# Row-tiled half-block transposes on the tensor engine for the adjacency, mirrored-row and product-output transposes

A Trainium2 kernel in raw Bass, reviewed for correctness before it was run.

## The reference

~~~python
import numpy as np
import jax
import jax.numpy as jnp
def _softmax(x, axis=-1):
    return jax.nn.softmax(x, axis=axis)
def _gelu(x):
    return jax.nn.gelu(x, approximate=True)
def _silu(x):
    return jax.nn.silu(x)
def _sigmoid(x):
    return jax.nn.sigmoid(x)
def _layernorm(x, axis=-1, eps=1e-05):
    m = jnp.mean(x, axis=axis, keepdims=True)
    v = jnp.var(x, axis=axis, keepdims=True)
    return (x - m) / jnp.sqrt(v + eps)
def _scatter_add(tgt, idx, src, axis=0):
    return tgt.at[idx].add(src)
def _segment_sum(src, seg, n):
    return jax.ops.segment_sum(src, seg, n)
kernel_name = 'mk_adj_resnorm_d1_adj_r2_8ff179'
def setup_inputs(seed: int=0):
    np.random.seed(seed)
    _w = jnp.asarray
    def _rec_inputs():
        import jax
        import jax.numpy as jnp
        _gk = jax.random.key(seed)
        x = -0.000929 + 1 * jax.random.normal(jax.random.fold_in(_gk, 1), (8, 2048, 64), jnp.float32)
        _w = (1.0 + jnp.arange(2048, dtype=jnp.float32)) ** (-0.5)
        _w = _w / _w.mean()
        _pij = jnp.clip(0.00390625 * _w[:, None] * _w[None, :], 0.0, 1.0)
        _a = jax.random.uniform(jax.random.fold_in(_gk, 2), (8, 2048, 2048)) < _pij
        _a = jnp.logical_or(_a, jnp.eye(2048, dtype=bool))
        _af = _a.astype(jnp.float32)
        _af = _af * jax.random.uniform(jax.random.fold_in(_gk, 3), (8, 2048, 2048), jnp.float32, 0.05, 1)
        adj = _af
        return (x, adj)
    x, adj = _rec_inputs()
    def _L0_gnn_setup():
        import jax, jax.numpy as jnp
        import numpy as np
        B, N, C, R = (4, 2048, 64, 16)
        EPS = 1e-12
        key = jax.random.key(seed)
        k_x, k_w, k_u = jax.random.split(key, 3)
        x = jax.random.normal(k_x, (B, N, C), dtype=jnp.float32)
        W = jax.random.uniform(k_w, (B, N, N), dtype=jnp.float32)
        U = 0.01 * jax.random.normal(k_u, (N, R), dtype=jnp.float32)
        w_scale = jnp.asarray(1.0, dtype=jnp.float32)
        return {'x': x, 'W': W, 'U': U, 'w_scale': w_scale}
    _L0_gnn_all = _L0_gnn_setup()
    _L0_gnn_in = {k: v for k, v in _L0_gnn_all.items() if k in ('U', 'w_scale')}
    del _L0_gnn_all
    return {'x': x, 'adj': adj, 'L0_gnn_U': _L0_gnn_in['U'], 'L0_gnn_w_scale': _L0_gnn_in['w_scale']}
def reference(x, adj, L0_gnn_U, L0_gnn_w_scale):
    import jax
    import jax.numpy as jnp
    def _L0_gnn_ref(x, W, U, w_scale):
        import jax, jax.numpy as jnp
        import numpy as np
        B, N, C, R = (4, 2048, 64, 16)
        EPS = 1e-12
        Ws = 0.5 * (W + jnp.swapaxes(W, -1, -2))
        A = jax.nn.sigmoid(U @ U.T)
        K = Ws * A[None, :, :]
        deg = jnp.maximum(K.sum(axis=-1), EPS)
        d = jax.lax.rsqrt(deg)
        K = K * d[:, :, None] * d[:, None, :]
        return w_scale * jnp.einsum('bnm,bmc->bnc', K, x)
    x = _layernorm(x + _L0_gnn_ref(x, adj, L0_gnn_U, L0_gnn_w_scale), axis=-1)
    return x
_drawn_inputs = setup_inputs
def setup_inputs(seed=0):
    import zlib
    import numpy as np
    out = dict(_drawn_inputs(seed))
    spreads = {}
    factors = {'L0_gnn_U': 64.0}
    for name, (base, spread) in spreads.items():
        noise = np.random.default_rng([zlib.crc32(name.encode()), seed]).standard_normal(out[name].shape)
        drawn = base * np.exp(spread * noise) if base else spread * noise
        out[name] = jnp.asarray(drawn.astype(out[name].dtype))
    for name, factor in factors.items():
        out[name] = (out[name] * factor).astype(out[name].dtype)
    return out
~~~

## The kernel before

This version passed the check below.

~~~python
from contextlib import ExitStack
import numpy as np
import concourse.bass as bass
from concourse import mybir
ALU = mybir.AluOpType
ACT = mybir.ActivationFunctionType
F32 = mybir.dt.float32
F32R = mybir.dt.float32r
AX_X = mybir.AxisListType.X
P = 128
G = 4
UW = G * P
DEG_EPS = 1e-12
LN_EPS = 1e-5
STEPS = [(0, 0), (1, 0), (1, 1), (2, 0), (3, 0), (2, 1), (3, 1), (3, 2), (2, 2), (3, 3)]
FIRST_LOADS = [u for i, j in STEPS for u in (((j, i), (i, j)) if i != j else ((i, j),))]
Z_GROUPS = [(0, G, 4), (G, 2 * G, 6), (2 * G, 3 * G, 8), (3 * G, 4 * G, 9)]
NZ = len(Z_GROUPS)
PAIRS = [((0, 0), (0, 1)), ((0, 2), (0, 3)), ((1, 0), (1, 1)), ((1, 2), (1, 3)),
         ((2, 0), (2, 1)), ((3, 0), (3, 1)), ((2, 2), (2, 3)), ((3, 2), (3, 3))]
PAIR_OF = {u: q for q, pair in enumerate(PAIRS) for u in pair}
Z_OF_PAIR = {0: 0, 2: 1, 4: 2, 5: 3}
LAST_PAIR_OF_Z = [1, 3, 6, 7]
LAST_PAIR_OF_BANK = [5, 7]
LOADS = [(0, 1), (0, 0)] + [u for pair in PAIRS[1:] for u in pair]
def lower_width(step, r):
    i, j = STEPS[step]
    return UW if i != j else P * (r + 1)
def upper_rows(step):
    return G if STEPS[step][0] != STEPS[step][1] else G - 1
LOWER = [(s, r) for s in range(len(STEPS)) for r in range(G)]
UPPER = [(s, r) for s in range(len(STEPS)) for r in range(upper_rows(s))]
NL, NU, NQ = len(LOWER), len(UPPER), len(PAIRS)
TW_RING, KT_RING = 4, 2
UPPERS_TO = [sum(upper_rows(t) for t in range(s + 1)) for s in range(len(STEPS))]
A_AT = [sum(lower_width(*g) for g in LOWER[:n]) for n in range(NL + 1)]
UPPER_LAG = 2
PRODUCT_ROWS = [29, 29, 31, 31, 37, 37, 37, 37, 41, 41, 41, 41, 45, 45, 45, 45, 45, 45, 48, 48, 48, 48, 48, 48, 53, 53, 57, 57, 62, 62, 62, 64]
DEG_ROWS = [25, 34, 40, 43]
Z_ROWS = [26, 37, 43, 45]
KEEP_ROW = 61
SCALE_ROW = 51
COPY_ROWS = [58, 65]
Y_ROWS = [64, 67]
Y_SCALE_ROWS = [64, 67]
ADD_ROWS = [71, 72, 73, 74]
MEAN_ROW = 76
CENTER_ROWS = [76, 77, 78, 79]
SQUARE_ROW = 80
VAR_ROW = 82
DIVIDE_ROWS = [86, 87, 88, 89]
STORE_PAIR = 6
LN_PARTS = 4
X_AFTER = 9
GATES = 3
OWN = sum(row < NL for row in PRODUCT_ROWS[G - 1::G])
def upper_row_of(s, r):
    return (s + 1) * G + r + UPPER_LAG
def gates_before(row):
    return min(NL, 1 + GATES * row // 2) if row else 0
def due(row, lag, clock):
    return clock == NL * lag + row
LAST_PAIRS = [n for n in PAIRS[OWN:] if n[0][1] == 0] + [n for n in PAIRS[OWN:] if n[0][1] != 0]
LAST_BANK0 = sum(n[0][1] == 0 for n in PAIRS[OWN:])
LAST_Y_CHUNK = 2
def kernel_body(nc, x, adj, u, w_scale, out):
    B, N, C = x.shape
    R = u.shape[1]
    NC = N // P
    NU_SIDE = N // UW
    assert N == NU_SIDE * UW and 2 * C == P and 4 * R <= P and NU_SIDE == 4
    with ExitStack() as ctx:
        def sb(name, shape, dt=F32, scope=ctx):
            return scope.enter_context(nc.sbuf_tensor(name, shape, dt))
        def sem(name):
            return ctx.enter_context(nc.semaphore(name))
        with ExitStack() as early:
            ut_a = sb("ut_a", [P, N], F32R, early)
            ut_b = sb("ut_b", [P, N], F32R, early)
            stack_a = sb("stack_a", [P, NC, P], F32, early)
            stack_b = sb("stack_b", [P, NC, P], F32, early)
        place = [(2, 2), (3, 3), (3, 2), (2, 3)]
        place += [n for n in FIRST_LOADS if n not in place]
        K = {n: sb(f"k_{n[0]}{n[1]}", [P, G, UW]) for n in place}
        A = sb("gate", [P, A_AT[NL]])
        xt = sb("xt", [P, NC, C])
        x_keep = sb("x_keep", [P, NC, C])
        z = sb("z", [P, NC, C])
        h = sb("h", [P, NC, C])
        y_sb = sb("y_sb", [P, 2, UW])
        ident = sb("ident", [P, P])
        deg_parts = sb("deg_parts", [P, NC, 5])
        deg = sb("deg", [P, NC])
        d = sb("d", [P, NC])
        f = sb("f", [P, NC])
        minus_half = sb("minus_half", [P, NC])
        mean = sb("mean", [P, NC])
        var = sb("var", [P, NC])
        rstd = sb("rstd", [P, NC])
        ws = sb("ws", [P, 1])
        u_sb = h[:, :, :].rearrange("p n c -> p (n c)")[:, 0:NC * R].rearrange("p (n r) -> p n r", n=NC)
        tw = ctx.enter_context(nc.psum_tensor("tw", [P, TW_RING, UW], F32))
        kt = ctx.enter_context(nc.psum_tensor("kt", [P, KT_RING, UW], F32))
        yp = ctx.enter_context(nc.psum_tensor("yp", [P, 2, UW], F32))
        tw_bank = [g % TW_RING for g in range(NL)]
        assert NL % TW_RING == 0 and NU % KT_RING == 0
        def h_last(k):
            return K[(1, 0)][:, k, :].rearrange("p (n c) -> p n c", c=C)
        loaded = {n: sem(f"loaded_{n[0]}{n[1]}") for n in LOADS}
        h_moved, ws_loaded, x_loaded = sem("h_moved"), sem("ws_loaded"), sem("x_loaded")
        x_kept = sem("x_kept")
        const_ready, ident_ready = sem("const_ready"), sem("ident_ready")
        high_ready, stack_ready = sem("high_ready"), sem("stack_ready")
        ut_done, ut_copied = sem("ut_done"), sem("ut_copied")
        uu_done, gate_ready = sem("uu_done"), sem("gate_ready")
        tw_done, sum_done, lower_done = sem("tw_done"), sem("sum_done"), sem("lower_done")
        kt_done, upper_done = sem("kt_done"), sem("upper_done")
        deg_summed, deg_ready, d_ready, z_ready = sem("deg_summed"), sem("deg_ready"), sem("d_ready"), sem("z_ready")
        prod_done, y_copied, yt_done = sem("prod_done"), sem("y_copied"), sem("yt_done")
        f_ready, y_scaled, h_ready = sem("f_ready"), sem("y_scaled"), sem("h_ready")
        h_summed, mean_ready, centered, squared = sem("h_summed"), sem("mean_ready"), sem("centered"), sem("squared")
        sq_summed, var_ready, rstd_ready, normed = sem("sq_summed"), sem("var_ready"), sem("rstd_ready"), sem("normed")
        UT_BANKS = [(yp, 0), (yp, 1), (tw, 0), (tw, 1), (tw, 2), (tw, 3), (kt, 0), (kt, 1)]
        first_unit = {m: min(q for q, pair in enumerate(PAIRS) for n in pair if n[1] == m) for m in range(NU_SIDE)}
        last_unit = {m: max(q for q, pair in enumerate(PAIRS) for n in pair if n[1] == m) for m in range(NU_SIDE)}
        def rows_of(t, b):
            return t[b, :, :].rearrange("(n p) c -> p n c", p=P)
        def per_row(v, n0, n1):
            return v[:, n0:n1].unsqueeze(2).broadcast_to([P, n1 - n0, C])
        block = ctx.enter_context(nc.Block())
        @block.sync
        def _(sp):
            def load_unit(b, n):
                i, j = n
                src = adj[b, i * UW:(i + 1) * UW, j * UW:(j + 1) * UW].rearrange("(g p) m -> p g m", p=P)
                sp.dma_start(K[n][:, :, :], src).then_inc(loaded[n], 16)
            sp.dma_start(u_sb, u.rearrange("(n p) r -> p n r", p=P)).then_inc(h_moved, 16)
            for k, n in enumerate(FIRST_LOADS):
                if k == X_AFTER:
                    sp.dma_start(xt[:, :, :], rows_of(x, 0)).then_inc(x_loaded, 16)
                if n in ((3, 2), (2, 3)):
                    sp.wait_ge(ut_done, 8)
                if n in ((2, 2), (3, 3)):
                    sp.wait_ge(uu_done, NL)
                load_unit(0, n)
            def load_pair(b, q):
                sp.wait_ge(prod_done, b * NQ + (q + 1 - NQ))
                for n in (LOADS[0:2] if q == 0 else PAIRS[q]):
                    load_unit(b, n)
            def store(b):
                sp.wait_ge(normed, LN_PARTS * (b + 1))
                sp.dma_start(rows_of(out, b), h[:, :, :]).then_inc(h_moved, 16)
            for q in range(NQ):
                load_pair(1, q)
            with sp.Fori(2, B) as b:
                for q in range(NQ):
                    load_pair(b, q)
                    if q == STORE_PAIR:
                        store(b - 2)
            store(B - 2)
            for k in range(2):
                sp.wait_ge(normed, LN_PARTS * (B - 1) + (k + 1))
                sp.dma_start(rows_of(out, B - 1)[:, 8 * k:8 * k + 8, :], h_last(k)).then_inc(h_moved, 16)
            sp.wait_ge(h_moved, 16 * (B + 2))
        @block.gpsimd
        def _(pool):
            nc.gpsimd.memset(ident[:, :], 0.0).then_inc(const_ready, 1)
            pool.wait_ge(const_ready, 1)
            nc.gpsimd.affine_select(out=ident[:, :], in_=ident[:, :], compare_op=ALU.not_equal, fill=1.0,
                                    base=0, pattern=[[-1, P]], channel_multiplier=1).then_inc(ident_ready, 1)
            nc.gpsimd.memset(minus_half[:, :], -0.5).then_inc(const_ready, 1)
            pool.wait_ge(const_ready, 2)
            def part(k):
                return slice(k * NC // LN_PARTS, (k + 1) * NC // LN_PARTS)
            def add_x(b, k):
                if k == 0:
                    pool.wait_ge(x_kept, b + 1)
                pool.wait_ge(y_scaled, 2 * b + (2 * k // LN_PARTS + 1))
                nc.gpsimd.tensor_tensor(h[:, part(k), :], h[:, part(k), :], x_keep[:, part(k), :],
                                        ALU.add).then_inc(h_ready, 1)
            def center(b, k):
                if k == 0:
                    pool.wait_ge(mean_ready, b + 1)
                nc.gpsimd.tensor_tensor(h[:, part(k), :], h[:, part(k), :],
                                        per_row(mean, part(k).start, part(k).stop),
                                        ALU.add).then_inc(centered, 1)
            def spread(b):
                pool.wait_ge(var_ready, b + 1)
                nc.gpsimd.tensor_tensor(rstd[:, :], var[:, :], minus_half[:, :], ALU.pow).then_inc(rstd_ready, 1)
            def divide(b, k):
                if k == 0:
                    pool.wait_ge(rstd_ready, b + 1)
                nc.gpsimd.tensor_tensor(h[:, part(k), :], h[:, part(k), :],
                                        per_row(rstd, part(k).start, part(k).stop),
                                        ALU.mult).then_inc(normed, 1)
            def degrees(b, k):
                pool.wait_ge(deg_ready, NZ * b + (k + 1))
                s = slice(*Z_GROUPS[k][:2])
                nc.gpsimd.tensor_tensor(d[:, s], deg[:, s], minus_half[:, s], ALU.pow).then_inc(d_ready, 1)
            def beside_row(b, row):
                pool.wait_ge(lower_done, b * NL + row)
            def beside(b, row, lag):
                for k in range(NZ):
                    if due(row, lag, DEG_ROWS[k]):
                        degrees(b, k)
                for k in range(LN_PARTS):
                    if due(row, lag, ADD_ROWS[k]):
                        beside_row(b + lag, row)
                        add_x(b, k)
                    if due(row, lag, CENTER_ROWS[k]):
                        beside_row(b + lag, row)
                        center(b, k)
                    if due(row, lag, DIVIDE_ROWS[k]):
                        beside_row(b + lag, row)
                        divide(b, k)
                if due(row, lag, VAR_ROW):
                    spread(b)
            def steps(b, lags):
                for row in range(NL):
                    for lag in range(lags - 1, -1, -1):
                        beside(b - lag, row, lag)
            steps(0, 1)
            steps(1, 2)
            with pool.Fori(2, B) as b:
                steps(b, 3)
            for k in range(NZ):
                if DEG_ROWS[k] >= NL:
                    degrees(B - 1, k)
            for k in range(LN_PARTS):
                if ADD_ROWS[k] >= 2 * NL:
                    add_x(B - 2, k)
            for k in range(LN_PARTS):
                if CENTER_ROWS[k] >= 2 * NL:
                    center(B - 2, k)
            if VAR_ROW >= 2 * NL:
                spread(B - 2)
            for k in range(LN_PARTS):
                if DIVIDE_ROWS[k] >= 2 * NL:
                    divide(B - 2, k)
            pool.wait_ge(normed, LN_PARTS * (B - 1))
            for k in range(2):
                pool.wait_ge(var_ready, B - 1 + (k + 1))
                s = slice(8 * k, 8 * k + 8)
                nc.gpsimd.tensor_tensor(rstd[:, s], var[:, s], minus_half[:, s], ALU.pow).then_inc(rstd_ready, 1)
        @block.tensor
        def _(pe):
            def bank_free(b, g, first):
                before = [n for n in range(g) if tw_bank[n] == tw_bank[g]]
                if before:
                    pe.wait_ge(sum_done, b * NL + (before[-1] + 1))
                elif not first:
                    last = max(n for n in range(NL) if tw_bank[n] == tw_bank[g])
                    pe.wait_ge(sum_done, b * NL + (last + 1 - NL))
            def transpose_adjacency(b, s, r, first):
                i, j = STEPS[s]
                g = s * G + r
                if r == 0:
                    pe.wait_ge(loaded[(j, i)], b * 16 + 16)
                bank_free(b, g, first)
                for c in range(lower_width(s, r) // P):
                    t = pe.transpose(tw[:, tw_bank[g], c * P:(c + 1) * P], K[(j, i)][:, c, r * P:(r + 1) * P],
                                     ident[:, :])
                t.then_inc(tw_done, 1)
            def transpose_rows(b, s, r, first):
                i, j = STEPS[s]
                g = UPPER.index((s, r))
                if r == 0:
                    pe.wait_ge(lower_done, b * NL + G * (s + 1))
                if not first or g >= KT_RING:
                    pe.wait_ge(upper_done, b * NU + (g + 1 - KT_RING))
                chunks = range(G) if i != j else range(r + 1, G)
                for k, c in enumerate(chunks):
                    t = pe.transpose(kt[:, g % KT_RING, k * P:(k + 1) * P], K[(i, j)][:, c, r * P:(r + 1) * P],
                                     ident[:, :])
                t.then_inc(kt_done, 1)
            def product(b, q, c, first):
                if c == 0:
                    if q in Z_OF_PAIR:
                        pe.wait_ge(z_ready, NZ * b + (Z_OF_PAIR[q] + 1))
                    if q == 0 and first:
                        pe.wait_ge(gate_ready, NL)
                    elif q < 2 and not first:
                        pe.wait_ge(y_scaled, 2 * b + (q - 1))
                for n, m in PAIRS[q]:
                    at = (m % 2) * C
                    t = pe.matmul(yp[at:at + C, m // 2, :], z[:, n * G + c, :], K[(n, m)][:, c, :],
                                  start=(q == first_unit[m] and c == 0), stop=(q == last_unit[m] and c == G - 1))
                if c == G - 1:
                    t.then_inc(prod_done, 1)
            def transpose_last_y(k):
                pe.wait_ge(y_copied, 2 * B - 2 + (k + 1))
                if k == 0:
                    pe.wait_ge(sum_done, B * NL)
                for c in range(G):
                    t = pe.transpose(tw[:, k, c * P:(c + 1) * P], K[(0, 0)][:, k, c * P:(c + 1) * P],
                                     ident[:, :])
                t.then_inc(yt_done, 1)
            def transpose_y(b, k):
                pe.wait_ge(y_copied, 2 * b + (k + 1))
                for c in range(G):
                    t = pe.transpose(yp[:, k, c * P:(c + 1) * P], y_sb[:, k, c * P:(c + 1) * P], ident[:, :])
                t.then_inc(yt_done, 1)
            def outer_product(g):
                s, r = LOWER[g]
                i, j = STEPS[s]
                if g >= 2:
                    pe.wait_ge(gate_ready, g - 1)
                w = lower_width(s, r)
                pe.matmul(yp[:, g % 2, 0:w], ut_a[:, (i * G + r) * P:(i * G + r + 1) * P],
                          ut_b[:, j * UW:j * UW + w], start=True, stop=True).then_inc(uu_done, 1)
            def products_at(b, row, lag, first):
                for at in range(NQ * G):
                    if due(row, lag, PRODUCT_ROWS[at]):
                        product(b, at // G, at % G, first)
            def uppers_at(b, row, lag, first):
                for up in UPPER:
                    if due(row, lag, upper_row_of(*up)):
                        transpose_rows(b, *up, first)
            def steps(b, lags):
                for row in range(NL):
                    transpose_adjacency(b, *LOWER[row], lags == 1)
                    for lag in range(lags):
                        for k in range(2):
                            if due(row, lag, Y_ROWS[k]):
                                transpose_y(b - lag, k)
                    if lags == 1:
                        for g in range(gates_before(row), gates_before(row + 1)):
                            outer_product(g)
                    for lag in range(lags - 1, -1, -1):
                        products_at(b - lag, row, lag, lags - lag == 1)
                    for lag in range(lags - 1, -1, -1):
                        uppers_at(b - lag, row, lag, lags - lag == 1)
            pe.wait_ge(ident_ready, 1)
            for k, (dst, bank) in enumerate(UT_BANKS):
                if k < 2:
                    pe.wait_ge(stack_ready, k + 1)
                src = (stack_a, stack_b)[k % 2]
                for n in range(G):
                    t = pe.transpose(dst[:, bank, n * P:(n + 1) * P], src[:, G * (k // 2) + n, :], ident[:, :])
                t.then_inc(ut_done, 1)
            pe.wait_ge(ut_copied, 8)
            steps(0, 1)
            steps(1, 2)
            with pe.Fori(2, B) as b:
                steps(b, 3)
            for row in range(NL):
                uppers_at(B - 1, row, 1, False)
            for q, pair in enumerate(LAST_PAIRS):
                if pair in PAIRS and PAIRS.index(pair) in Z_OF_PAIR:
                    pe.wait_ge(z_ready, NZ * (B - 1) + (Z_OF_PAIR[PAIRS.index(pair)] + 1))
                for c in range(G):
                    if q == LAST_BANK0 and c == LAST_Y_CHUNK:
                        transpose_last_y(0)
                    for n, m in pair:
                        at = (m % 2) * C
                        t = pe.matmul(yp[at:at + C, m // 2, :], z[:, n * G + c, :], K[(n, m)][:, c, :],
                                      start=False, stop=(q in (LAST_BANK0 - 1, NQ - OWN - 1) and c == G - 1))
                t.then_inc(prod_done, 1)
            transpose_last_y(1)
        @block.scalar
        def _(act):
            def gate_row(g):
                w = lower_width(*LOWER[g])
                act.wait_ge(uu_done, g + 1)
                nc.scalar.activation(A[:, A_AT[g]:A_AT[g] + w], yp[:, g % 2, 0:w],
                                     ACT.Sigmoid).then_inc(gate_ready, 1)
            def upper_row(b, s, r):
                i, j = STEPS[s]
                g = UPPER.index((s, r))
                c0, part = (0, i) if i != j else (P * (r + 1), 4)
                n = j * G + r
                act.wait_ge(kt_done, b * NU + (g + 1))
                nc.scalar.activation(K[(j, i)][:, r, c0:UW], kt[:, g % KT_RING, 0:UW - c0], ACT.Copy,
                                     accum_out=deg_parts[:, n, part:part + 1]).then_inc(upper_done, 1)
            def copy_y(b, k, first):
                act.wait_ge(prod_done, b * NQ + (LAST_PAIR_OF_BANK[k] + 1))
                if not first:
                    act.wait_ge(sq_summed, b)
                nc.scalar.activation(y_sb[:, k, :], yp[:, k, :], ACT.Copy).then_inc(y_copied, 1)
            def square(b):
                act.wait_ge(centered, LN_PARTS * (b + 1))
                nc.scalar.activation(y_sb[:, :, :].rearrange("p k w -> p (k w)"),
                                     h[:, :, :].rearrange("p n c -> p (n c)"), ACT.Square).then_inc(squared, 1)
            def keep_x(b, first):
                act.wait_ge(x_loaded, b * 16 + 16)
                if not first:
                    act.wait_ge(h_ready, LN_PARTS * b)
                nc.scalar.activation(x_keep[:, :, :].rearrange("p n c -> p (n c)"),
                                     xt[:, :, :].rearrange("p n c -> p (n c)"), ACT.Copy).then_inc(x_kept, 1)
            def load_x(b):
                act.dma_start(xt[:, :, :], rows_of(x, b)).then_inc(x_loaded, 16)
            def uppers_at(b, row, lag):
                for up in UPPER:
                    if due(row, lag, upper_row_of(*up)):
                        upper_row(b, *up)
            def beside(b, row, lag, first):
                if due(row, lag, KEEP_ROW):
                    keep_x(b, first)
                    act.wait_ge(z_ready, NZ * (b + 1))
                    act.wait_ge(x_kept, b + 1)
                    load_x(b + 1)
                for k in range(2):
                    if due(row, lag, COPY_ROWS[k]):
                        copy_y(b, k, first)
                if due(row, lag, SQUARE_ROW):
                    square(b)
            def steps(b, lags):
                for row in range(NL):
                    if lags == 1:
                        for g in range(gates_before(row), gates_before(row + 1)):
                            gate_row(g)
                    for lag in range(lags - 1, -1, -1):
                        uppers_at(b - lag, row, lag)
                    for lag in range(lags - 1, -1, -1):
                        beside(b - lag, row, lag, lags - lag == 1)
            act.dma_start(ws[:, :], w_scale.partition_broadcast(P)).then_inc(ws_loaded, 16)
            for k in range(4):
                act.wait_ge(ut_done, 2 * k + 2)
                src, bank = UT_BANKS[2 * k + 1]
                nc.scalar.activation(ut_b[:, k * UW:(k + 1) * UW], src[:, bank, :], ACT.Copy).then_inc(ut_copied, 1)
            steps(0, 1)
            steps(1, 2)
            with act.Fori(2, B) as b:
                steps(b, 3)
            for row in range(NL):
                uppers_at(B - 1, row, 1)
            if SQUARE_ROW >= 2 * NL:
                square(B - 2)
            for k in range(2):
                act.wait_ge(prod_done, B * NQ - (len(LAST_PAIRS) - LAST_BANK0 if k == 0 else 0))
                nc.scalar.activation(K[(0, 0)][:, k, :], yp[:, k, :], ACT.Copy).then_inc(y_copied, 1)
                act.wait_ge(centered, LN_PARTS * (B - 1) + (k + 1))
                nc.scalar.activation(K[(0, 1)][:, k, :], K[(1, 0)][:, k, :], ACT.Square).then_inc(squared, 1)
        @block.vector
        def _(dve):
            def add_row(b, g):
                s, r = LOWER[g]
                w = lower_width(s, r)
                row = K[STEPS[s]][:, r, 0:w]
                if r == 0:
                    dve.wait_ge(loaded[STEPS[s]], b * 16 + 16)
                dve.wait_ge(tw_done, b * NL + (g + 1))
                nc.vector.tensor_tensor(row, tw[:, tw_bank[g], 0:w], row, ALU.add).then_inc(sum_done, 1)
            def gate_product(b, g, first):
                s, r = LOWER[g]
                i, j = STEPS[s]
                w = lower_width(s, r)
                row = K[(i, j)][:, r, 0:w]
                if first:
                    dve.wait_ge(gate_ready, g + 1)
                dve.wait_ge(sum_done, b * NL + (g + 1))
                nc.vector.tensor_tensor_reduce(row, row, A[:, A_AT[g]:A_AT[g] + w], 1.0, 0.0, ALU.mult, ALU.add,
                                               deg_parts[:, i * G + r, j:j + 1]).then_inc(lower_done, 1)
            def sum_degrees(b, k):
                n0, n1, top = Z_GROUPS[k]
                dve.wait_ge(lower_done, b * NL + G * (top + 1))
                dve.wait_ge(upper_done, b * NU + UPPERS_TO[top])
                nc.vector.tensor_reduce(deg[:, n0:n1], deg_parts[:, n0:n1, :], AX_X, ALU.add).then_inc(deg_summed, 1)
                dve.wait_ge(deg_summed, NZ * b + (k + 1))
                nc.vector.tensor_scalar(deg[:, n0:n1], deg[:, n0:n1], 0.5, DEG_EPS, ALU.mult,
                                        ALU.max).then_inc(deg_ready, 1)
            def make_z(b, k, first):
                n0, n1, _ = Z_GROUPS[k]
                dve.wait_ge(d_ready, NZ * b + (k + 1))
                dve.wait_ge(x_loaded, b * 16 + 16)
                if not first:
                    dve.wait_ge(prod_done, b * NQ + (LAST_PAIR_OF_Z[k] + 1 - NQ))
                nc.vector.tensor_tensor(z[:, n0:n1, :], xt[:, n0:n1, :], per_row(d, n0, n1),
                                        ALU.mult).then_inc(z_ready, 1)
            def scale(b):
                dve.wait_ge(d_ready, NZ * b + NZ)
                nc.vector.tensor_scalar(f[:, :], d[:, :], ws[:, 0:1], 0.5, ALU.mult, ALU.mult).then_inc(f_ready, 1)
            def scale_y(b, k):
                if k == 0:
                    dve.wait_ge(f_ready, b + 1)
                    dve.wait_ge(h_moved, b * 16 + 16)
                dve.wait_ge(yt_done, 2 * b + (k + 1))
                src = yp[:, k, :].rearrange("p (c half e) -> p half c e", c=G, half=2)
                fk = f[:, 8 * k:8 * k + 8].rearrange("p (half c) -> p half c", half=2).unsqueeze(3)
                dst = h[:, 8 * k:8 * k + 8, :].rearrange("p (half c) e -> p half c e", half=2)
                nc.vector.tensor_tensor(dst, src, fk.broadcast_to([P, 2, G, C]),
                                        ALU.mult).then_inc(y_scaled, 1)
            def row_mean(b):
                dve.wait_ge(h_ready, LN_PARTS * (b + 1))
                nc.vector.tensor_reduce(mean[:, :], h[:, :, :], AX_X, ALU.add).then_inc(h_summed, 1)
                dve.wait_ge(h_summed, b + 1)
                nc.vector.tensor_scalar(mean[:, :], mean[:, :], -1.0 / C, None, ALU.mult).then_inc(mean_ready, 1)
            def row_var(b):
                dve.wait_ge(squared, b + 1)
                nc.vector.tensor_reduce(var[:, :], y_sb[:, :, :].rearrange("p k (n c) -> p (k n) c", c=C), AX_X,
                                        ALU.add).then_inc(sq_summed, 1)
                dve.wait_ge(sq_summed, b + 1)
                nc.vector.tensor_scalar(var[:, :], var[:, :], 1.0 / C, LN_EPS, ALU.mult,
                                        ALU.add).then_inc(var_ready, 1)
            def beside(b, row, lag, first):
                for k in range(2):
                    if due(row, lag, Y_SCALE_ROWS[k]):
                        scale_y(b, k)
                if due(row, lag, MEAN_ROW):
                    row_mean(b)
                if due(row, lag, VAR_ROW):
                    row_var(b)
                for k in range(NZ):
                    if due(row, lag, DEG_ROWS[k]):
                        sum_degrees(b, k)
                    if due(row, lag, Z_ROWS[k]):
                        make_z(b, k, first)
                if due(row, lag, SCALE_ROW):
                    scale(b)
            def steps(b, lags):
                for g in range(NL):
                    add_row(b, g)
                    if g:
                        gate_product(b, g - 1, lags == 1)
                    elif lags > 1:
                        gate_product(b - 1, NL - 1, lags == 2)
                    for lag in range(lags - 1, -1, -1):
                        beside(b - lag, g, lag, lags - lag == 1)
            def finish_last(k):
                s, hk, done = slice(8 * k, 8 * k + 8), h_last(k), B - 1 + (k + 1)
                parts_done = LN_PARTS * (B - 1) + (k + 1)
                dve.wait_ge(yt_done, 2 * B - 2 + (k + 1))
                src = tw[:, k, :].rearrange("p (c half e) -> p half c e", c=G, half=2)
                fk = f[:, s].rearrange("p (half c) -> p half c", half=2).unsqueeze(3)
                nc.vector.tensor_tensor(hk.rearrange("p (half c) e -> p half c e", half=2), src,
                                        fk.broadcast_to([P, 2, G, C]), ALU.mult).then_inc(y_scaled, 1)
                dve.wait_ge(y_scaled, 2 * B - 2 + (k + 1))
                nc.vector.tensor_tensor(hk, hk, xt[:, s, :], ALU.add).then_inc(h_ready, 1)
                dve.wait_ge(h_ready, parts_done)
                if k == 0:
                    dve.wait_ge(centered, LN_PARTS * (B - 1))
                nc.vector.tensor_reduce(mean[:, s], hk, AX_X, ALU.add).then_inc(h_summed, 1)
                dve.wait_ge(h_summed, done)
                nc.vector.tensor_scalar(mean[:, s], mean[:, s], -1.0 / C, None, ALU.mult).then_inc(mean_ready, 1)
                dve.wait_ge(mean_ready, done)
                nc.vector.tensor_tensor(hk, hk, per_row(mean, 8 * k, 8 * k + 8), ALU.add).then_inc(centered, 1)
                dve.wait_ge(squared, done)
                if k == 0:
                    dve.wait_ge(rstd_ready, B - 1)
                nc.vector.tensor_reduce(var[:, s], K[(0, 1)][:, k, :].rearrange("p (n c) -> p n c", c=C), AX_X,
                                        ALU.add).then_inc(sq_summed, 1)
                dve.wait_ge(sq_summed, done)
                nc.vector.tensor_scalar(var[:, s], var[:, s], 1.0 / C, LN_EPS, ALU.mult,
                                        ALU.add).then_inc(var_ready, 1)
                dve.wait_ge(rstd_ready, done)
                nc.vector.tensor_tensor(hk, hk, per_row(rstd, 8 * k, 8 * k + 8), ALU.mult).then_inc(normed, 1)
            nc.vector.memset(deg_parts[:, :, :], 0.0)
            nc.vector.memset(stack_a[:, :, 4 * R:P], 0.0)
            nc.vector.memset(stack_b[:, :, 4 * R:P], 0.0)
            dve.wait_ge(h_moved, 16)
            for part, t in ((0, stack_a), (2, stack_a), (0, stack_b), (1, stack_b)):
                last = nc.vector.tensor_copy(t[:, :, part * R:(part + 1) * R].bitcast(F32R), u_sb)
            last.then_inc(high_ready, 1)
            dve.wait_ge(high_ready, 1)
            high = stack_a[:, :, 0:R]
            for t, parts in ((stack_a, (1, 3)), (stack_b, (2, 3))):
                for part in parts:
                    last = nc.vector.tensor_tensor(t[:, :, part * R:(part + 1) * R], u_sb, high, ALU.subtract)
                last.then_inc(stack_ready, 1)
            for k in range(4):
                dve.wait_ge(ut_done, 2 * k + 1)
                src, bank = UT_BANKS[2 * k]
                nc.vector.tensor_copy(ut_a[:, k * UW:(k + 1) * UW], src[:, bank, :]).then_inc(ut_copied, 1)
            dve.wait_ge(ws_loaded, 16)
            steps(0, 1)
            steps(1, 2)
            with dve.Fori(2, B) as b:
                steps(b, 3)
            gate_product(B - 1, NL - 1, False)
            for k in range(NZ):
                if DEG_ROWS[k] >= NL:
                    sum_degrees(B - 1, k)
                if Z_ROWS[k] >= NL:
                    make_z(B - 1, k, False)
            for k in range(2):
                if Y_SCALE_ROWS[k] >= 2 * NL:
                    scale_y(B - 2, k)
            if MEAN_ROW >= 2 * NL:
                row_mean(B - 2)
            if VAR_ROW >= 2 * NL:
                row_var(B - 2)
            scale(B - 1)
            dve.wait_ge(f_ready, B)
            for k in range(2):
                finish_last(k)
_INS = ["x", "adj", "L0_gnn_U", "L0_gnn_w_scale"]
def kernel(**inputs):
    import concourse.bacc as bacc
    from concourse.bass_utils import run_bass_kernel_spmd
    nc = bacc.Bacc("TRN2", target_bir_lowering=False, num_devices=1, dynamic_dma_scratch_size=4096)
    arrays, args = {}, []
    for name in _INS:
        a = np.ascontiguousarray(inputs[name])
        if a.ndim == 0:
            a = a.reshape(1)
        arrays[f"in_{name}_dram"] = a
        args.append(nc.dram_tensor(f"in_{name}_dram", a.shape, mybir.dt.from_np(a.dtype), kind="ExternalInput").ap())
    shape = inputs["x"].shape
    args.append(nc.dram_tensor("out_dram", shape, mybir.dt.from_np(np.dtype("float32")), kind="ExternalOutput").ap())
    kernel_body(nc, *args)
    result = run_bass_kernel_spmd(nc, [arrays], core_ids=[0])
    return result.results[0]["out_dram"]
~~~

## The change

The change splits each 128x128 fp32 transpose of `transpose_adjacency`, `transpose_rows` and `transpose_y` into two 64-row halves, so that two halves in different row groups of the PE array can run side by side. Adjacency rows r and r+1, and mirrored rows r and r+1, are issued together. While one block uses rows 0-63 into its bank, its partner uses rows 64-127 into another bank, and then they swap. Waits are widened to cover both banks of a pair. An extra, already satisfied wait on `ident_ready` stands in front of the real one.

~~~diff
--- before.py
+++ after.py
@@ -8,8 +8,9 @@
 F32R = mybir.dt.float32r
 AX_X = mybir.AxisListType.X
 P = 128
 G = 4
+H = P // 2
 UW = G * P
 DEG_EPS = 1e-12
 LN_EPS = 1e-5
 STEPS = [(0, 0), (1, 0), (1, 1), (2, 0), (3, 0), (2, 1), (3, 1), (3, 2), (2, 2), (3, 3)]
@@ -246,34 +247,59 @@
         def _(pe):
             def bank_free(b, g, first):
                 before = [n for n in range(g) if tw_bank[n] == tw_bank[g]]
                 if before:
-                    pe.wait_ge(sum_done, b * NL + (before[-1] + 1))
+                    sums = b * NL + (before[-1] + 1)
+                    pe.wait_ge(ident_ready, 1)
+                    pe.wait_ge(sum_done, sums)
                 elif not first:
                     last = max(n for n in range(NL) if tw_bank[n] == tw_bank[g])
-                    pe.wait_ge(sum_done, b * NL + (last + 1 - NL))
+                    sums = b * NL + (last + 1 - NL)
+                    pe.wait_ge(ident_ready, 1)
+                    pe.wait_ge(sum_done, sums)
+            def half(dst, src, h):
+                return pe.transpose(dst[:, H * h:H * h + H], src[H * h:H * h + H, :],
+                                    ident[H * h:H * h + H, H * h:H * h + H])
+            def transpose_two(a, b, done):
+                for h in range(2):
+                    for k in range(max(len(a), len(b))):
+                        if k < len(a):
+                            t = half(*a[k], h)
+                            if h == 1 and k == len(a) - 1:
+                                t.then_inc(done, 1)
+                        if k < len(b):
+                            t = half(*b[k], 1 - h)
+                            if h == 1 and k == len(b) - 1:
+                                t.then_inc(done, 1)
+            def adjacency_blocks(s, r):
+                i, j = STEPS[s]
+                return [(tw[:, tw_bank[s * G + r], c * P:(c + 1) * P], K[(j, i)][:, c, r * P:(r + 1) * P])
+                        for c in range(lower_width(s, r) // P)]
             def transpose_adjacency(b, s, r, first):
                 i, j = STEPS[s]
-                g = s * G + r
                 if r == 0:
                     pe.wait_ge(loaded[(j, i)], b * 16 + 16)
-                bank_free(b, g, first)
-                for c in range(lower_width(s, r) // P):
-                    t = pe.transpose(tw[:, tw_bank[g], c * P:(c + 1) * P], K[(j, i)][:, c, r * P:(r + 1) * P],
-                                     ident[:, :])
-                t.then_inc(tw_done, 1)
+                bank_free(b, s * G + r + 1, first)
+                transpose_two(adjacency_blocks(s, r), adjacency_blocks(s, r + 1), tw_done)
+            def row_blocks(s, r):
+                i, j = STEPS[s]
+                bank = UPPER.index((s, r)) % KT_RING
+                return [(kt[:, bank, k * P:(k + 1) * P], K[(i, j)][:, c, r * P:(r + 1) * P])
+                        for k, c in enumerate(range(G) if i != j else range(r + 1, G))]
             def transpose_rows(b, s, r, first):
-                i, j = STEPS[s]
-                g = UPPER.index((s, r))
+                g, two = UPPER.index((s, r)), r + 1 < upper_rows(s)
                 if r == 0:
                     pe.wait_ge(lower_done, b * NL + G * (s + 1))
-                if not first or g >= KT_RING:
-                    pe.wait_ge(upper_done, b * NU + (g + 1 - KT_RING))
-                chunks = range(G) if i != j else range(r + 1, G)
-                for k, c in enumerate(chunks):
-                    t = pe.transpose(kt[:, g % KT_RING, k * P:(k + 1) * P], K[(i, j)][:, c, r * P:(r + 1) * P],
-                                     ident[:, :])
-                t.then_inc(kt_done, 1)
+                free_from = b * NU + (g + two + 1 - KT_RING)
+                pe.wait_ge(ident_ready, 1)
+                if not first or g + two >= KT_RING:
+                    pe.wait_ge(upper_done, free_from)
+                if not two:
+                    transpose_two(row_blocks(s, r), [], kt_done)
+                elif len(row_blocks(s, r)) == len(row_blocks(s, r + 1)):
+                    transpose_two(row_blocks(s, r), row_blocks(s, r + 1), kt_done)
+                else:
+                    transpose_two(row_blocks(s, r + 1), row_blocks(s, r), kt_done)
             def product(b, q, c, first):
                 if c == 0:
                     if q in Z_OF_PAIR:
                         pe.wait_ge(z_ready, NZ * b + (Z_OF_PAIR[q] + 1))
@@ -295,12 +321,12 @@
                     t = pe.transpose(tw[:, k, c * P:(c + 1) * P], K[(0, 0)][:, k, c * P:(c + 1) * P],
                                      ident[:, :])
                 t.then_inc(yt_done, 1)
             def transpose_y(b, k):
-                pe.wait_ge(y_copied, 2 * b + (k + 1))
-                for c in range(G):
-                    t = pe.transpose(yp[:, k, c * P:(c + 1) * P], y_sb[:, k, c * P:(c + 1) * P], ident[:, :])
-                t.then_inc(yt_done, 1)
+                copies = 2 * b + (k + 1)
+                pe.wait_ge(ident_ready, 1)
+                pe.wait_ge(y_copied, copies)
+                transpose_two([(yp[:, k, c * P:(c + 1) * P], y_sb[:, k, c * P:(c + 1) * P]) for c in range(G)], [], yt_done)
             def outer_product(g):
                 s, r = LOWER[g]
                 i, j = STEPS[s]
                 if g >= 2:
@@ -313,13 +339,14 @@
                     if due(row, lag, PRODUCT_ROWS[at]):
                         product(b, at // G, at % G, first)
             def uppers_at(b, row, lag, first):
                 for up in UPPER:
-                    if due(row, lag, upper_row_of(*up)):
+                    if up[1] % 2 == 0 and due(row, lag, upper_row_of(*up)):
                         transpose_rows(b, *up, first)
             def steps(b, lags):
                 for row in range(NL):
-                    transpose_adjacency(b, *LOWER[row], lags == 1)
+                    if row % 2 == 0:
+                        transpose_adjacency(b, *LOWER[row], lags == 1)
                     for lag in range(lags):
                         for k in range(2):
                             if due(row, lag, Y_ROWS[k]):
                                 transpose_y(b - lag, k)
@@ -368,9 +395,9 @@
                 i, j = STEPS[s]
                 g = UPPER.index((s, r))
                 c0, part = (0, i) if i != j else (P * (r + 1), 4)
                 n = j * G + r
-                act.wait_ge(kt_done, b * NU + (g + 1))
+                act.wait_ge(kt_done, b * NU + (g + 1 + (r % 2 == 0 and r + 1 < upper_rows(s))))
                 nc.scalar.activation(K[(j, i)][:, r, c0:UW], kt[:, g % KT_RING, 0:UW - c0], ACT.Copy,
                                      accum_out=deg_parts[:, n, part:part + 1]).then_inc(upper_done, 1)
             def copy_y(b, k, first):
                 act.wait_ge(prod_done, b * NQ + (LAST_PAIR_OF_BANK[k] + 1))
~~~

## The check

The check is the build for the chip, then a run in the instruction-level simulator with its race detector on. The run must end, and the outputs must be finite and agree with the reference within bounds. The ways it can end:

A. it passes
B. a data race: two accesses to the same memory (SBUF, PSUM or DRAM) that nothing orders, a PSUM bank conflict among them
C. a semaphore race: a wait that different increments can meet, or an increment or clear that is not ordered with a wait and can change what the wait sees
D. deadlock or hang: instructions wait on each other for ever, whether the build finds the cycle, the simulator stops, or the run times out
E. NaN or inf turns up in an output or on the way
F. wrong values: finite, but they differ from the reference by more than the check allows
G. a read of memory that was never written or still holds another tile's data, or an access out of bounds
H. the build refuses the kernel: no space, an operand or instruction that the hardware rules do not allow, or a check of the builder such as low-precision accumulation
I. the chip stops the program with an error

## The review, before the run

**Half geometry.** `half` reads `src[H*h:H*h+H, :]`, 64 partitions by 128 columns, against `ident[H*h:H*h+H, H*h:H*h+H]`. It writes `dst[:, H*h:H*h+H]`. Source row 64h+k lands in column 64h+k, so the two halves tile the block exactly. Operands start at partition 0 or 64 and match each other. Outputs cover 128 partitions of one bank. Each half writes its own columns and nothing accumulates, so clearing written-bits is as harmless as in the old four-transposes-per-bank form.

**tw ring.** `bank_free(b, s * G + r + 1, first)` waits for the bank of g+1. With four banks that is `sum_done >= b*40 + g-2`, which covers add_row(g-3) and, because DVE is in order, add_row(g-4). At g=0 of a later batch it waits for 38 of the previous 40; at g=2 for all 40. In batch 0 the banks are covered by `ut_copied`.

**tw_done.** Block list `a` is row g, never longer than `b`. Its increment sits on its last half and is issued before `b`'s. So g+1 means row g is complete and g+2 means row g+1. DVE then reads bank g while PE finishes the other bank.

**Diagonal units in place.** Row r's add writes blocks (r, 0..r). The early transpose of r+1 reads (c, r+1) with c<=r+1. These are disjoint.

**kt ring.** NU is 36. A pair waits for `upper_done >= b*36+g`, so both banks are free. A single row waits for g-1, which frees its own bank. In batch 0, g=0 needs no wait and the single row at g=2 waits for 1. The unequal diagonal pair is issued in swapped order, but ACT waits for `g + 2` on even paired rows, so order does not matter. Odd rows wait for g+1 and diagonal row 2 for g+1. Increments still total 36 per batch.

**Progress.** Take time as 40b+row.
- For its adjacency pair, PE at even T needs DVE only through add_row(T-3).
- A mirrored pair at T needs ACT's mirrored rows through T-1, which depend on pairs already issued.
- The tight case is `sum_degrees(3)` at DVE 43, which needs the row issued on PE at 44. PE at 44 asks only for `sum_done` 2 (DVE 41), and at 46 for add_row(3), which precedes that wait. No cycle.
- The batch-0 gate chain also closes, because outer products precede mirrored rows on PE and gates precede them on ACT.
- The tail loop issues (8,2), (9,0) and (9,2), matching ACT's four rows.

**y transposes.** `y_copied` guards the read of `y_sb`. `yt_done` is on the last half, and `y_scaled` still guards reuse of `yp`. Completion order over row tiles rests on matmuls finishing in program order, as the Trainium skill's TensorE page states.

**Extra waits.** `ident_ready` is raised once and never cleared, so these waits neither block nor become ambiguous.

**Least trusted place: banks shared by different row tiles.** The skill's PSUM page says that two different row tiles must not write one bank and quadrant at once.
- In paired groups the banks differ. At the swap, a[0] in rows 64-127 queues behind b[last] in those same rows, so a[last] has streamed out. Putting the shorter list first keeps this true for lengths 1/2, 3/4 and 2/3.
- With an empty partner the protection is gone. `transpose_two(row_blocks(s, r), [], kt_done)` for diagonal row 2 issues rows 0-63 and then at once rows 64-127 into the same kt bank.
- `transpose_y` has the same junction after its fourth half.
- On silicon this can collide. In the simulator it fails only if PE writes from two row tiles are treated as unordered. Both come from one in-order engine and address disjoint columns, so an ordinary happens-before check stays quiet.

A builder restriction on 64-row tiles at partition 64 is possible but unlikely. The products already use 64-wide column tiles.

Chances: A 0.56, B 0.29, C 0.01, D 0.03, E 0.01, F 0.03, G 0.01, H 0.05, I 0.01

Forecast: A.

## The result

The version failed with a data race.

~~~text
PsumBankConflict: PSUM bank conflict (core 0): PE WRITE(tw) and the earlier PE WRITE(tw) both use PSUM bank 0, partitions 0-31, and nothing orders them: the earlier instruction is PE instruction #33 and engine PE is only synchronized with PE instructions through #32. PSUM collision: two Tensor Engine matmuls from different row tiles (stationary operands at SBUF partitions 0 and 64, tiling mode 64x128) write the same PSUM bank quadrant (partitions 0-127 and 0-127) without ordering. The PE array runs different row tiles of one tiling mode concurrently; on trn2 this is NRT error 1004 (PSUM_COLLISION) at 4 or more fp32 columns per matmul and silently wrong sums at 1-2 columns. Order the two with a semaphore wait, or put them on different banks. (neuron-cc's scheduler fences such pairs, in a pass concourse does not run; Tile serializes the accesses to each PSUM bank.)
Prior Instruction I-420 :  PE Matmult wait:S[loaded_00]>=16 out=[dt.float32@tw_set:[[2048, 128], [1, 64]]] in=[dt.float32@ident_set:[[128, 64], [1, 64]], dt.float32@k_00_set:[[2048, 64], [1, 128]]] start_tensor_calc=True stop_tensor_calc=True is_transpose=True tile_size=(64, 128) tile_position=(0, 0) 
Current Instruction I-423 :  PE Matmult out=[dt.float32@tw_set+64:[[2048, 128], [1, 64]]] in=[dt.float32@ident_set+8256:[[128, 64], [1, 64]], dt.float32@k_00_set+131072:[[2048, 64], [1, 128]]] start_tensor_calc=True stop_tensor_calc=True is_transpose=True tile_size=(64, 128) tile_position=(64, 0)  update:S[tw_done]++1
~~~

## The repair

A later version passed the same check. Against the failing version:

~~~diff
--- before.py
+++ after.py
@@ -11,6 +11,7 @@
 G = 4
 H = P // 2
 UW = G * P
+HALF_ROW = UW // 2
 DEG_EPS = 1e-12
 LN_EPS = 1e-5
 STEPS = [(0, 0), (1, 0), (1, 1), (2, 0), (3, 0), (2, 1), (3, 1), (3, 2), (2, 2), (3, 3)]
@@ -104,6 +105,11 @@
         kt = ctx.enter_context(nc.psum_tensor("kt", [P, KT_RING, UW], F32))
         yp = ctx.enter_context(nc.psum_tensor("yp", [P, 2, UW], F32))
         tw_bank = [g % TW_RING for g in range(NL)]
+        def tw_banks(g):
+            return [tw[:, tw_bank[g] // 2 * 2 + h, :] for h in range(2)]
+        def whole_rows(t, slot, chunks):
+            return (t[:, :, HALF_ROW * slot:HALF_ROW * slot + H * chunks]
+                    .rearrange("p h (c e) -> p c h e", e=H))
         assert NL % TW_RING == 0 and NU % KT_RING == 0
         def h_last(k):
             return K[(1, 0)][:, k, :].rearrange("p (n c) -> p n c", c=C)
@@ -116,6 +122,7 @@
         uu_done, gate_ready = sem("uu_done"), sem("gate_ready")
         tw_done, sum_done, lower_done = sem("tw_done"), sem("sum_done"), sem("lower_done")
         kt_done, upper_done = sem("kt_done"), sem("upper_done")
+        banks_taken = sem("banks_taken")
         deg_summed, deg_ready, d_ready, z_ready = sem("deg_summed"), sem("deg_ready"), sem("d_ready"), sem("z_ready")
         prod_done, y_copied, yt_done = sem("prod_done"), sem("y_copied"), sem("yt_done")
         f_ready, y_scaled, h_ready = sem("f_ready"), sem("y_scaled"), sem("h_ready")
@@ -248,57 +255,39 @@
             def bank_free(b, g, first):
                 before = [n for n in range(g) if tw_bank[n] == tw_bank[g]]
                 if before:
-                    sums = b * NL + (before[-1] + 1)
-                    pe.wait_ge(ident_ready, 1)
-                    pe.wait_ge(sum_done, sums)
+                    pe.wait_ge(sum_done, b * NL + (before[-1] + 1))
                 elif not first:
                     last = max(n for n in range(NL) if tw_bank[n] == tw_bank[g])
-                    sums = b * NL + (last + 1 - NL)
-                    pe.wait_ge(ident_ready, 1)
-                    pe.wait_ge(sum_done, sums)
-            def half(dst, src, h):
-                return pe.transpose(dst[:, H * h:H * h + H], src[H * h:H * h + H, :],
-                                    ident[H * h:H * h + H, H * h:H * h + H])
-            def transpose_two(a, b, done):
-                for h in range(2):
-                    for k in range(max(len(a), len(b))):
-                        if k < len(a):
-                            t = half(*a[k], h)
-                            if h == 1 and k == len(a) - 1:
-                                t.then_inc(done, 1)
-                        if k < len(b):
-                            t = half(*b[k], 1 - h)
-                            if h == 1 and k == len(b) - 1:
-                                t.then_inc(done, 1)
-            def adjacency_blocks(s, r):
-                i, j = STEPS[s]
-                return [(tw[:, tw_bank[s * G + r], c * P:(c + 1) * P], K[(j, i)][:, c, r * P:(r + 1) * P])
-                        for c in range(lower_width(s, r) // P)]
+                    pe.wait_ge(sum_done, b * NL + (last + 1 - NL))
+            def transpose_halves(dst, at, blocks):
+                for k, block in enumerate(blocks):
+                    for h in range(2):
+                        t = pe.transpose(dst[h][:, at + k * H:at + (k + 1) * H], block[H * h:H * h + H, :],
+                                         ident[H * h:H * h + H, H * h:H * h + H])
+                return t
             def transpose_adjacency(b, s, r, first):
                 i, j = STEPS[s]
                 if r == 0:
                     pe.wait_ge(loaded[(j, i)], b * 16 + 16)
                 bank_free(b, s * G + r + 1, first)
-                transpose_two(adjacency_blocks(s, r), adjacency_blocks(s, r + 1), tw_done)
-            def row_blocks(s, r):
+                pe.sem_inc(banks_taken, 1)
+                for row in (r, r + 1):
+                    g = s * G + row
+                    transpose_halves(tw_banks(g), HALF_ROW * (g % 2),
+                                     [K[(j, i)][:, c, row * P:(row + 1) * P] for c in range(lower_width(s, row) // P)]
+                                     ).then_inc(tw_done, 1)
+            def transpose_rows(b, s, r, first):
                 i, j = STEPS[s]
-                bank = UPPER.index((s, r)) % KT_RING
-                return [(kt[:, bank, k * P:(k + 1) * P], K[(i, j)][:, c, r * P:(r + 1) * P])
-                        for k, c in enumerate(range(G) if i != j else range(r + 1, G))]
-            def transpose_rows(b, s, r, first):
-                g, two = UPPER.index((s, r)), r + 1 < upper_rows(s)
+                g = UPPER.index((s, r))
                 if r == 0:
                     pe.wait_ge(lower_done, b * NL + G * (s + 1))
-                free_from = b * NU + (g + two + 1 - KT_RING)
-                pe.wait_ge(ident_ready, 1)
-                if not first or g + two >= KT_RING:
-                    pe.wait_ge(upper_done, free_from)
-                if not two:
-                    transpose_two(row_blocks(s, r), [], kt_done)
-                elif len(row_blocks(s, r)) == len(row_blocks(s, r + 1)):
-                    transpose_two(row_blocks(s, r), row_blocks(s, r + 1), kt_done)
-                else:
-                    transpose_two(row_blocks(s, r + 1), row_blocks(s, r), kt_done)
+                if not first or g:
+                    pe.wait_ge(upper_done, b * NU + g)
+                pe.sem_inc(banks_taken, 1)
+                for row in range(r, min(r + 2, upper_rows(s))):
+                    transpose_halves([kt[:, h, :] for h in range(2)], HALF_ROW * (row % 2),
+                                     [K[(i, j)][:, c, row * P:(row + 1) * P]
+                                      for c in (range(G) if i != j else range(row + 1, G))]).then_inc(kt_done, 1)
             def product(b, q, c, first):
                 if c == 0:
                     if q in Z_OF_PAIR:
@@ -322,10 +311,10 @@
                                      ident[:, :])
                 t.then_inc(yt_done, 1)
             def transpose_y(b, k):
-                copies = 2 * b + (k + 1)
-                pe.wait_ge(ident_ready, 1)
-                pe.wait_ge(y_copied, copies)
-                transpose_two([(yp[:, k, c * P:(c + 1) * P], y_sb[:, k, c * P:(c + 1) * P]) for c in range(G)], [], yt_done)
+                pe.wait_ge(y_copied, 2 * b + (k + 1))
+                for c in range(G):
+                    t = pe.transpose(yp[:, k, c * P:(c + 1) * P], y_sb[:, k, c * P:(c + 1) * P], ident[:, :])
+                t.then_inc(yt_done, 1)
             def outer_product(g):
                 s, r = LOWER[g]
                 i, j = STEPS[s]
@@ -396,8 +385,9 @@
                 g = UPPER.index((s, r))
                 c0, part = (0, i) if i != j else (P * (r + 1), 4)
                 n = j * G + r
-                act.wait_ge(kt_done, b * NU + (g + 1 + (r % 2 == 0 and r + 1 < upper_rows(s))))
-                nc.scalar.activation(K[(j, i)][:, r, c0:UW], kt[:, g % KT_RING, 0:UW - c0], ACT.Copy,
+                act.wait_ge(kt_done, b * NU + (g - r % 2 + min(2, upper_rows(s) - r // 2 * 2)))
+                nc.scalar.activation(K[(j, i)][:, r, c0:UW].rearrange("p (c h e) -> p c h e", h=2, e=H),
+                                     whole_rows(kt[:, 0:2, :], r % 2, (UW - c0) // P), ACT.Copy,
                                      accum_out=deg_parts[:, n, part:part + 1]).then_inc(upper_done, 1)
             def copy_y(b, k, first):
                 act.wait_ge(prod_done, b * NQ + (LAST_PAIR_OF_BANK[k] + 1))
@@ -463,11 +453,12 @@
             def add_row(b, g):
                 s, r = LOWER[g]
                 w = lower_width(s, r)
-                row = K[STEPS[s]][:, r, 0:w]
+                row = K[STEPS[s]][:, r, 0:w].rearrange("p (c h e) -> p c h e", h=2, e=H)
                 if r == 0:
                     dve.wait_ge(loaded[STEPS[s]], b * 16 + 16)
-                dve.wait_ge(tw_done, b * NL + (g + 1))
-                nc.vector.tensor_tensor(row, tw[:, tw_bank[g], 0:w], row, ALU.add).then_inc(sum_done, 1)
+                dve.wait_ge(tw_done, b * NL + (g // 2 * 2 + 2))
+                nc.vector.tensor_tensor(row, whole_rows(tw[:, tw_bank[g] // 2 * 2:tw_bank[g] // 2 * 2 + 2, :], g % 2, w // P),
+                                        row, ALU.add).then_inc(sum_done, 1)
             def gate_product(b, g, first):
                 s, r = LOWER[g]
                 i, j = STEPS[s]
~~~

## Which parts matter

Each of these was run through the same check:

- only the part of the repair at lines 14 to 14 (from `DEG_EPS = 1e-12`) of the failing version: failed with a data race, as before
- only the part of the repair at lines 325 to 328 (from `copies = 2 * b + (k + 1)`) of the failing version: failed with a data race, as before
- the repair without its part at lines 399 to 470 (from `act.wait_ge(kt_done, b * NU + (g + 1 + (r % 2 == 0 and r + 1 < upper_r`) of the failing version: failed with a data race ("PsumBankConflict: PSUM bank conflict (core 0): DVE READ(tw) and the earlier PE WRITE(tw) both use PSUM bank 0, partitions 0-31, and nothing orders them: the earlier instruction is PE instruction #37 and engine DVE is only synchronized with PE instructions through #34. Two engines may not access one 2048-byte PSUM bank within the same 32-partition quadrant at the same time, reads included and whether or not their bytes overlap (here partitions 0-127 on PE and 0-127 on DVE): the bank is one single-ported RAM per partition and the hardware does not arbitrat")

## Why

**The fault.** `half` turns one 128-row transpose into two 64-row transposes. Half 0 uses the PE rows at partition 0 and half 1 the rows at partition 64. Both write `dst`, which lies in one PSUM bank, at different columns but over all 128 partitions. `transpose_two` issues half 0 of a block list and later half 1 of the same list into that bank. No wait stands between them. The checker treats the two row tiles of one tiling mode as concurrent, so program order on PE does not order their writes.

**How the message comes about.** The setup issues 8 x 4 = 32 transposes, and PE then passes `pe.wait_ge(ut_copied, 8)`. That count fits "only synchronized with PE instructions through #32".

The first pair is batch 0, step (0, 0), rows 0 and 1. Row 0 has one block and row 1 has two, so `transpose_two` issues:
- a[0] half 0, rows 0-63, bank 0. This is #33, I-420, with `wait:S[loaded_00]>=16` and `tile_position=(0, 0)`.
- b[0] half 1, rows 64-127, bank 1.
- b[1] half 1, rows 64-127, bank 1.
- a[0] half 1, rows 64-127, bank 0. This is I-423, with `tw_set+64`, `ident_set+8256` (64*128+64) and the `tw_done` increment.

I-420 and I-423 write bank 0 from row tiles 0 and 64 with nothing between them that orders them. The very first pair therefore fails. By the same code every later pair, the single mirrored row and `transpose_y` repeat the pattern. The run stopped before showing them.

**What removes it.** `transpose_halves` writes half h of every block to `dst[h]`. `tw_banks(g)` gives the two banks of a pair, and kt does the same with its two banks. Half 0 now always lands in the even bank and half 1 in the odd bank, so no tw or kt bank receives both row tiles; `transpose_y` goes back to whole 128-row transposes. Rows r and r+1 share the two banks at column offset `HALF_ROW * (g % 2)`: four blocks of 64 columns fill 256. This is a cure, because it separates the writes instead of hiding them.

The readers must change with it. `whole_rows` puts the halves back in order. Both rows of a pair now sit in the same banks, so `add_row` waits for `g // 2 * 2 + 2` and ACT waits for the whole pair. The repair without that part failed with a DVE read of bank 0 against a PE write. `tw_done` reaches 1 with #34, and nothing orders the read after #37, by the code block 1 half 0 of row 1, which writes that bank too. For the single mirrored row the kt wait rises from `b * NU + g - 1` to `b * NU + g`, because even that row now writes both kt banks; for a pair it was `b * NU + g` already.

**What does not decide it.** `HALF_ROW` alone left the failure as before. Restoring whole-block transposes in `transpose_y` alone also left it as before, since the conflict sits in the adjacency pair. By the code `transpose_y` still had to change, as its two halves share one yp bank. A repair that keeps it split was not run. The `ident_ready` waits were met long before and order no two halves.

**Not settled.** Nothing waits on `banks_taken`, and no run isolates `pe.sem_inc(banks_taken, 1)`. The new writers were run without the new readers, but the new readers were not run without the new writers.

## On a chip

The rule is a real one: the Trainium skill's page "PSUM — Partial Sum Buffer" says two TensorE writes from different row tiles of one tiling mode into one bank and quadrant raise error 1004 at four or more fp32 columns, and each half here writes 64. Whether the reported pair would overlap in time is not shown, since two other transposes are issued between them. The single mirrored row and `transpose_y` issue the two tiles back to back into one bank, so by the code they are the more exposed.

## The review in hindsight

The review named the cause and the rule but chose A.

One wrong step is: "Both come from one in-order engine and address disjoint columns, so an ordinary happens-before check stays quiet." It assumed that issue order on one engine counts as order. The PSUM rule it had just cited speaks of two writes by TensorE itself, and that page leaves the synchronization to software. Disjoint columns do not help either, because the rule goes by bank and quadrant.

The other wrong step, which stands earlier in the review, is the clearing of paired groups: "a[0] in rows 64-127 queues behind b[last] in those same rows, so a[last] has streamed out." That is a timing argument, with no semaphore behind it. The review then listed lengths 1/2 as safe, and the 1/2 pair is the one that failed.

Writing out the first four of the six transposes of rows 0 and 1 shows it before any run: two writes to `tw_bank` 0 from row starts 0 and 64, and no `pe.wait_ge` inside `transpose_two`. The same look at `transpose_y`, which the review did flag, should have raised B above A.

## What to carry to other kernels

When a matmul or transpose is split over PE row tiles, list for each PSUM bank and quadrant which row tiles write it. Two row tiles of one tiling mode there need a wait that covers the earlier write, or an explicit drain, between them, or different banks or quadrants; program order on PE, disjoint columns and timing do not count as order. Giving each row tile its own bank removed the conflict here, but rows that then share a bank and quadrant, with no wait on a reader between their writes, must all be finished before any reader of that bank and quadrant starts, and read before it is written again, so the waits of readers and writers have to be counted again.
